# A change to a kernel

A Trainium2 kernel in raw Bass. Each change is traced through the code before it is run; then its result is given, and at the end why.

## The inputs

From the reference program:

~~~python
kernel_name = 'mk_cond_resid_d2_seqx_r4_b7c9f4'
_drawn_inputs = setup_inputs
def setup_inputs(seed: int=0):
    np.random.seed(seed)
    _w = jnp.asarray
    def _rec_inputs():
        import jax
        import jax.numpy as jnp
        _rk = jax.random.key(seed)
        x = -0.000125 + 0.9999 * jax.random.normal(jax.random.fold_in(_rk, 1), (32, 256, 256), jnp.float32)
        _lenS = 256 - jax.random.randint(jax.random.fold_in(_rk, 7), (32,), 0, max(1, 256 // 4) + 1, jnp.int32)
        _lenS2 = 256 - jax.random.randint(jax.random.fold_in(_rk, 8), (32,), 0, max(1, 256 // 4) + 1, jnp.int32)
        cond_1024 = 0.00782532 + 1.00527 * jax.random.normal(jax.random.fold_in(_rk, 11), (32, 256), jnp.float32)
        return (x, cond_1024)
    x, cond_1024 = _rec_inputs()
    def _L0_cond_setup():
        import jax, jax.numpy as jnp
        import numpy as np
        INV_SQRT2 = 0.7071067811865476
        key = jax.random.key(seed)
        k1, k2, k3, k4 = jax.random.split(key, 4)
        B, N, d = (8, 1024, 256)
        scale = 1.0 / np.sqrt(d)
        return {'v': jax.random.normal(k1, (B, N, d), dtype=jnp.float32), 'q_pool': jax.random.normal(k2, (B, d), dtype=jnp.float32), 'W1': jax.random.normal(k3, (d, d), dtype=jnp.float32) * scale, 'b1': jnp.zeros((d,), dtype=jnp.float32), 'W2': jax.random.normal(k4, (d, d), dtype=jnp.float32) * scale, 'b2': jnp.zeros((d,), dtype=jnp.float32)}
    _L0_cond_all = _L0_cond_setup()
    _L0_cond_in = {k: v for k, v in _L0_cond_all.items() if k in ('W1', 'b1', 'W2', 'b2')}
    del _L0_cond_all
    def _L1_cond_setup():
        import jax, jax.numpy as jnp
        import numpy as np
        N, T, D, H = (64, 128, 256, 256)
        key = jax.random.key(seed)
        k1, k2, k3, k4 = jax.random.split(key, 4)
        x = jax.random.normal(k1, (N, T, D), dtype=jnp.float32)
        h0 = jax.random.normal(k2, (N, H), dtype=jnp.float32)
        Wx = jax.random.normal(k3, (D, H), dtype=jnp.float32) / np.sqrt(D)
        Wh = jax.random.normal(k4, (H, H), dtype=jnp.float32) / np.sqrt(H)
        b = jnp.zeros((H,), dtype=jnp.float32)
        return {'x': x, 'h0': h0, 'Wx': Wx, 'Wh': Wh, 'b': b}
    _L1_cond_all = _L1_cond_setup()
    _L1_cond_in = {k: v for k, v in _L1_cond_all.items() if k in ('Wx', 'Wh', 'b')}
    del _L1_cond_all
    return {'x': x, 'cond_1024': cond_1024, 'L0_cond_W1': _L0_cond_in['W1'], 'L0_cond_b1': _L0_cond_in['b1'], 'L0_cond_W2': _L0_cond_in['W2'], 'L0_cond_b2': _L0_cond_in['b2'], 'L1_cond_Wx': _L1_cond_in['Wx'], 'L1_cond_Wh': _L1_cond_in['Wh'], 'L1_cond_b': _L1_cond_in['b']}
def setup_inputs(seed=0):
    import zlib
    import numpy as np
    out = dict(_drawn_inputs(seed))
    spreads = {'L0_cond_b1': (0.0, 0.8), 'L0_cond_b2': (0.0, 0.8), 'L1_cond_b': (0.0, 0.475)}
    factors = {}
    for name, (base, spread) in spreads.items():
        noise = np.random.default_rng([zlib.crc32(name.encode()), seed]).standard_normal(out[name].shape)
        drawn = base * np.exp(spread * noise) if base else spread * noise
        out[name] = jnp.asarray(drawn.astype(out[name].dtype))
    for name, factor in factors.items():
        out[name] = (out[name] * factor).astype(out[name].dtype)
    return out
~~~

## The kernel

This version passes the check below.

~~~python
from contextlib import ExitStack
import concourse.bass as bass
from concourse import mybir
F32 = mybir.dt.float32
BF16 = mybir.dt.bfloat16
ALU = mybir.AluOpType
ACT = mybir.ActivationFunctionType
P = 128
DMA = 16
def build(nc, x, w1_cond, w2, wx, wh, b_rows, out):
    CHUNKS, HALVES, N = x.shape[1:]
    D = HALVES * P
    B = w1_cond.shape[2] - D - 2
    CS = N // B
    T = CHUNKS * CS
    assert (B, D, T, CS) == (32, 256, 256, 16)
    TURN, PART = 8, 4
    TURNS = T // TURN
    with ExitStack() as ctx:
        def sb(name, shape, dt=F32):
            return ctx.enter_context(nc.sbuf_tensor(name, shape, dt))
        def sem(name):
            return ctx.enter_context(nc.semaphore(name))
        w1_t = sb("w1_t", [P, HALVES, D + B + 2])
        cond_t = w1_t[:, :, D:D + B]
        w2_t = sb("w2_t", [P, HALVES, D])
        wx_sb = sb("wx_sb", [P, HALVES, D])
        wh_sb = sb("wh_sb", [P, HALVES, D])
        half_b = sb("half_b", [P, HALVES, 2])
        ones = sb("ones", [P, P], BF16)
        b_parts = sb("b_parts", [P, D])
        table_t = sb("table_t", [P, 1])
        z = sb("z", [P, HALVES, B])
        tanh_z = sb("tanh_z", [P, HALVES, B])
        tanh_z2 = sb("tanh_z2", [P, HALVES, B])
        silu2 = sb("silu2", [P, HALVES, B])
        g_t = sb("g_t", [P, HALVES, B])
        x1 = sb("x1", [P, CHUNKS, HALVES, N])
        x_ring = sb("x_ring", [P, HALVES, TURN * B])
        h_ring = sb("h_ring", [P, HALVES, TURN * B])
        bank_e = [ctx.enter_context(nc.psum_tensor(f"bank_e{q}", [P, 512], F32)) for q in range(2)]
        bank_l = [[ctx.enter_context(nc.psum_tensor(f"bank_l{q}{e}", [P, 512], F32)) for e in range(2)]
                  for q in range(2)]
        gate_bank = [ctx.enter_context(nc.psum_tensor(f"gate_bank_{m}", [P, 512], F32)) for m in range(HALVES)]
        z_ps = [[gate_bank[m][:, 0:B] for m in range(HALVES)], [bank_l[1][m][:, 256:256 + B] for m in range(HALVES)]]
        idle_ps = bank_e[1][:, 256:512]
        def high_half(tile):
            return tile.bitcast(BF16).rearrange("p (n two) -> p n two", two=2)[:, :, 1]
        def z_of(s, m, steps=1):
            part, of = divmod(s, PART)
            return bank_l[part][of % 2][:, of // 2 * B:(of // 2 + steps) * B] if m else \
                bank_e[part][:, of * B:(of + steps) * B]
        b_loaded = sem("b_loaded")
        w1_loaded = [sem(f"w1_loaded_{k}") for k in range(HALVES)]
        w2_loaded = sem("w2_loaded")
        wx_loaded = sem("wx_loaded")
        wh_loaded = sem("wh_loaded")
        x_first_loaded = sem("x_first_loaded")
        x_loaded = [sem(f"x_loaded_{c}") for c in range(CHUNKS)]
        ones_ready = sem("ones_ready")
        b_cleared = sem("b_cleared")
        b_ready = sem("b_ready")
        half_b_ready = sem("half_b_ready")
        z1_product = sem("z1_product")
        z2_product = sem("z2_product")
        z_ready = sem("z_ready")
        tanh_z1_ready = sem("tanh_z1_ready")
        tanh_z2_ready = sem("tanh_z2_ready")
        silu_ready = sem("silu_ready")
        g_ready = sem("g_ready")
        first_input_ready = sem("first_input_ready")
        input_ready = [sem(f"input_ready_{q}") for q in range(2)]
        z_whole = [sem(f"z_whole_{m}") for m in range(HALVES)]
        h_ready = [[sem(f"h_ready_{s}{m}") for m in range(HALVES)] for s in range(TURN)]
        x1_ready = sem("x1_ready")
        out_ready = sem("out_ready")
        out_stored = sem("out_stored")
        STORES = [(c, 0, CS, (c + 1) * CS // 2) for c in range(CHUNKS - 1)]
        STORES += [(CHUNKS - 1, 0, 8, T // 2 - 4), (CHUNKS - 1, 8, 4, T // 2 - 2), (CHUNKS - 1, 12, 2, T // 2 - 1),
                   (CHUNKS - 1, 14, 1, T // 2), (CHUNKS - 1, 15, 1, T // 2 + 1)]
        FIRST = PART * B
        block = ctx.enter_context(nc.Block())
        @block.sync
        def _(sp):
            sp.dma_start(w1_t[:, 0, :], w1_cond[:, 0, :]).then_inc(w1_loaded[0], DMA)
            sp.dma_start(w2_t[:], w2).then_inc(w2_loaded, DMA)
            sp.dma_start(x1[:, 0, :, 0:FIRST], x[:, 0, :, 0:FIRST]).then_inc(x_first_loaded, DMA)
            sp.dma_start(wx_sb[:], wx).then_inc(wx_loaded, DMA)
            sp.dma_start(wh_sb[:], wh).then_inc(wh_loaded, DMA)
            sp.dma_start(x1[:, 0, :, FIRST:N], x[:, 0, :, FIRST:N]).then_inc(x_loaded[0], DMA)
            for c in range(1, CHUNKS):
                if c == 1:
                    sp.wait_ge(h_ready[6][1], 1)
                if c == 2:
                    sp.wait_ge(h_ready[0][1], 2)
                sp.dma_start(x1[:, c, :, :], x[:, c, :, :]).then_inc(x_loaded[c], DMA)
            for c, first, steps, count in STORES:
                sp.wait_ge(out_ready, count)
                cols = slice(first * B, (first + steps) * B)
                sp.dma_start(out[:, c, :, cols], x1[:, c, :, cols]).then_inc(out_stored, DMA)
            sp.wait_ge(out_stored, DMA * len(STORES))
        @block.gpsimd
        def _(pool):
            nc.gpsimd.memset(b_parts[:], 0.0).then_inc(b_cleared, 1)
        @block.scalar
        def _(act):
            act.dma_start(w1_t[:, 1, :], w1_cond[:, 1, :]).then_inc(w1_loaded[1], DMA)
            act.wait_ge(b_cleared, 1)
            act.dma_start(b_parts[32:97:32, :], b_rows).then_inc(b_loaded, DMA)
            act.wait_ge(ones_ready, 1)
            nc.scalar.activation(table_t[:], ones[:, 0:1], ACT.Tanh)
            act.wait_ge(half_b_ready, 1)
            for m in range(HALVES):
                act.wait_ge(z1_product, m + 1)
                nc.scalar.activation(tanh_z[:, m, :], z_ps[0][m], ACT.Tanh, bias=half_b[:, m, 0:1],
                                     scale=0.5).then_inc(tanh_z1_ready, 1)
                nc.scalar.activation(z[:, m, :], z_ps[0][m], ACT.Identity, bias=w1_t[:, m, D + B:D + B + 1])\
                    .then_inc(z_ready, 1)
            for m in range(HALVES):
                act.wait_ge(z2_product, m + 1)
                nc.scalar.activation(tanh_z2[:, m, :], z_ps[1][m], ACT.Tanh, bias=half_b[:, m, 1:2],
                                     scale=0.25).then_inc(tanh_z2_ready, 1)
            for t in range(T):
                s = t % TURN
                for m in range(HALVES):
                    act.wait_ge(z_whole[m], t + 1)
                    nc.scalar.activation(h_ring[:, m, s * B:(s + 1) * B], z_of(s, m), ACT.Tanh)\
                        .then_inc(h_ready[s][m], 1)
        @block.tensor
        def _(pe):
            def warm_up(n):
                for _ in range(n):
                    nc.tensor.matmul(idle_ps, ones[:], ones[:, 0:1].to_broadcast([P, 256]), start=True, stop=True)
            def by_columns(out, weights, moving, start=False, stop=False):
                for q in range(0, P, 32):
                    done = nc.tensor.matmul(out[q:q + 32], weights[:, q:q + 32], moving,
                                            start=start, stop=stop, skip_group_check=True)
                return done
            def keep_warm(n):
                for _ in range(n):
                    by_columns(idle_ps, ones[:], ones[:, 0:1].to_broadcast([P, 256]), start=True, stop=True)
            def gate_product(layer, k, m, w_t, operand):
                return by_columns(z_ps[layer][m], w_t[:, k, m * P:(m + 1) * P], operand[:, k, :],
                                  start=(k == 0), stop=(k == HALVES - 1))
            def lay_bias(s, steps, m, opens=True):
                by_columns(z_of(s, m, steps), high_half(b_parts[:, m * P:(m + 1) * P]), ones[:, 0:steps * B],
                           start=opens)
            def lay_input(s, steps, k, m):
                stride = 2 if m else 1
                moving = x_ring[:, k, :].rearrange("p (s b) -> p s b", b=B)[:, s:s + (steps - 1) * stride + 1:stride, :]
                return by_columns(z_of(s, m, steps).rearrange("p (s b) -> p s b", b=B), wx_sb[:, k, m * P:(m + 1) * P],
                                  moving)
            def recur(s, k, m, h, start=False):
                return by_columns(z_of(s, m), wh_sb[:, k, m * P:(m + 1) * P], h, start=start, stop=(k == HALVES - 1))
            pe.wait_ge(ones_ready, 1)
            warm_up(10)
            for m in range(HALVES):
                for k in range(HALVES):
                    if m == 0:
                        pe.wait_ge(w1_loaded[k], DMA)
                    done = gate_product(0, k, m, w1_t, cond_t)
                done.then_inc(z1_product, 1)
            keep_warm(2)
            pe.wait_ge(w2_loaded, DMA)
            for k in range(HALVES):
                pe.wait_ge(silu_ready, k + 1)
                for m in range(HALVES):
                    done = gate_product(1, k, m, w2_t, silu2)
                    if k == HALVES - 1:
                        done.then_inc(z2_product, 1)
            keep_warm(3)
            pe.wait_ge(wh_loaded, DMA)
            for m in range(HALVES):
                for k in range(HALVES):
                    recur(0, k, m, cond_t[:, k, :], start=(k == 0))
            pe.wait_ge(b_ready, 2)
            lay_bias(0, 4, 0, opens=False)
            lay_bias(0, 2, 1, opens=False)
            lay_bias(1, 2, 1)
            pe.wait_ge(wx_loaded, DMA)
            for m in range(HALVES):
                for k in range(HALVES):
                    if m == 0:
                        pe.wait_ge(first_input_ready, k + 1)
                    done = lay_input(0, 2 if m else 4, k, m)
                done.then_inc(z_whole[m], 1)
            for k in range(HALVES):
                lay_input(1, 2, k, 1)
            def fill(s, turn):
                if s == 1:
                    pe.wait_ge(input_ready[1], turn)
                    lay_bias(4, 4, 0)
                    lay_input(4, 4, 0, 0)
                if s == 2:
                    lay_input(4, 4, 1, 0)
                    lay_bias(4, 2, 1)
                if s == 3:
                    lay_input(4, 2, 0, 1)
                    lay_input(4, 2, 1, 1)
                    lay_bias(5, 2, 1)
                if s == 4:
                    lay_input(5, 2, 0, 1)
                    lay_input(5, 2, 1, 1)
                    lay_bias(0, 4, 0)
                if s == 5:
                    pe.wait_ge(input_ready[0], turn)
                    lay_input(0, 4, 0, 0)
                    lay_bias(0, 2, 1)
                    lay_input(0, 2, 0, 1)
                if s == 6:
                    lay_input(0, 4, 1, 0)
                    lay_input(0, 2, 1, 1)
                if s == 7:
                    lay_bias(1, 2, 1)
                    lay_input(1, 2, 0, 1)
                    lay_input(1, 2, 1, 1)
            with nc.Fori(1, TURNS + 1, engines=bass.OrderedEngineSet([pe.engine]), head_slot={pe.engine: 0}) as turn:
                for s in range(TURN):
                    fill(s, turn)
                    for k in range(HALVES):
                        pe.wait_ge(h_ready[s][k], turn)
                        for m in range(HALVES):
                            done = recur((s + 1) % TURN, k, m, h_ring[:, k, s * B:(s + 1) * B])
                            if k == HALVES - 1:
                                done.then_inc(z_whole[m], 1)
        @block.vector
        def _(dve):
            def steps_of(turn, part):
                first = (turn * TURN + part * PART) % CS * B
                return turn * TURN // CS, slice(first, first + PART * B)
            def scale(turn, part, in_place):
                c, cols = steps_of(turn, part)
                raw = x1[:, c, :, cols].rearrange("p k (s b) -> p k s b", b=B)
                ring = x_ring[:, :, part * PART * B:(part + 1) * PART * B].rearrange("p k (s b) -> p k s b", b=B)
                return nc.vector.tensor_tensor(raw if in_place else ring, raw,
                                               g_t[:].unsqueeze(2).to_broadcast([P, HALVES, PART, B]), ALU.mult)
            def scale_first(k):
                raw, ring = (a[:, k, 0:PART * B].rearrange("p (s b) -> p s b", b=B) for a in (x1[:, 0], x_ring))
                nc.vector.tensor_tensor(ring, raw, g_t[:, k, :].unsqueeze(1).to_broadcast([P, PART, B]), ALU.mult)\
                    .then_inc(first_input_ready, 1)
            def add_out(t, steps=2):
                c, cols = t // CS, slice(t % CS * B, (t % CS + steps) * B)
                s = t % TURN
                nc.vector.tensor_tensor(x1[:, c, :, cols], x1[:, c, :, cols], h_ring[:, :, s * B:(s + steps) * B],
                                        ALU.add).then_inc(out_ready, 1)
            nc.vector.memset(ones[:], 1.0).then_inc(ones_ready, 1)
            for k in range(HALVES):
                dve.wait_ge(w1_loaded[k], DMA)
            nc.vector.tensor_scalar(half_b[:], w1_t[:, :, D + B:], 0.5, None, ALU.mult)\
                .then_inc(half_b_ready, 1)
            for m in range(HALVES):
                dve.wait_ge(z_ready, m + 1)
                dve.wait_ge(tanh_z1_ready, m + 1)
                nc.vector.scalar_tensor_tensor(out=silu2[:, m, :], in0=tanh_z[:, m, :], scalar=1.0, in1=z[:, m, :],
                                               op0=ALU.add, op1=ALU.mult).then_inc(silu_ready, 1)
            dve.wait_ge(b_loaded, DMA)
            nc.vector.tensor_tensor(b_parts[64:97, :], b_parts[64:97, :], high_half(b_parts[64:97, :]), ALU.subtract)\
                .then_inc(b_ready, 1)
            dve.wait_ge(b_ready, 1)
            nc.vector.tensor_tensor(b_parts[96:97, :], b_parts[96:97, :], high_half(b_parts[96:97, :]), ALU.subtract)\
                .then_inc(b_ready, 1)
            dve.wait_ge(x_first_loaded, DMA)
            for m in range(HALVES):
                dve.wait_ge(tanh_z2_ready, m + 1)
                nc.vector.tensor_scalar(g_t[:, m, :], tanh_z2[:, m, :], 0.5, 2.5, ALU.mult, ALU.add)\
                    .then_inc(g_ready, 1)
                dve.wait_ge(g_ready, m + 1)
                scale_first(m)
            dve.wait_ge(x_loaded[0], DMA)
            scale(0, 1, in_place=False).then_inc(input_ready[1], 1)
            dve.wait_ge(first_input_ready, HALVES)
            scale(0, 0, in_place=True).then_inc(x1_ready, 1)
            dve.wait_ge(input_ready[1], 1)
            scale(0, 1, in_place=True).then_inc(x1_ready, 1)
            for turn in range(TURNS):
                for pair in range(TURN // 2):
                    t = turn * TURN + 2 * pair
                    if pair % 2 == 0:
                        dve.wait_ge(x1_ready, 2 * turn + pair // 2 + 1)
                    if t == T - 2:
                        dve.wait_ge(h_ready[TURN - 2][1], TURNS)
                        add_out(t, steps=1)
                        dve.wait_ge(h_ready[TURN - 1][0], TURNS)
                        dve.wait_ge(h_ready[TURN - 1][1], TURNS)
                        add_out(t + 1, steps=1)
                        break
                    dve.wait_ge(h_ready[2 * pair + 1][1], turn + 1)
                    add_out(t)
                    part = pair // 2
                    if turn + 1 < TURNS:
                        if pair == 0:
                            dve.wait_ge(x_loaded[(turn + 1) * TURN // CS], DMA)
                        if pair % 2 == 0:
                            scale(turn + 1, part, in_place=False).then_inc(input_ready[part], 1)
                        else:
                            dve.wait_ge(input_ready[part], turn + 1 + part)
                            scale(turn + 1, part, in_place=True).then_inc(x1_ready, 1)
                    elif pair == 0:
                        nc.vector.memset(x_ring[:, :, 0:PART * B], 0.0).then_inc(input_ready[0], 1)
def kernel(**inputs):
    import numpy as np
    import concourse.bacc as bacc
    from concourse.bass_utils import run_bass_kernel_spmd
    def halves_apart(a):
        return np.asarray(a).reshape(2, P, -1).transpose(1, 0, 2)
    steps, features = inputs["x"].shape[1:]
    x = np.transpose(inputs["x"], (2, 1, 0)).reshape(2, P, steps // 16, -1)
    gate_b = np.stack([inputs["L0_cond_b1"], inputs["L0_cond_b2"]], axis=1)
    w1_cond = np.concatenate([np.transpose(inputs["L0_cond_W1"]), np.transpose(inputs["cond_1024"]), gate_b], axis=1)
    b = np.asarray(inputs["L1_cond_b"])
    laid = {
        "x": x.transpose(1, 2, 0, 3),
        "w1_cond": halves_apart(w1_cond),
        "w2": halves_apart(np.transpose(inputs["L0_cond_W2"])),
        "wx": halves_apart(inputs["L1_cond_Wx"]),
        "wh": halves_apart(inputs["L1_cond_Wh"]),
        "b_rows": np.stack([b, b, b]),
    }
    nc = bacc.Bacc("TRN2", target_bir_lowering=False, num_devices=1)
    arrays, args = {}, []
    for name, a in laid.items():
        a = np.ascontiguousarray(a)
        arrays[f"in_{name}"] = a
        args.append(nc.dram_tensor(f"in_{name}", a.shape, mybir.dt.from_np(a.dtype), kind="ExternalInput").ap())
    args.append(nc.dram_tensor("out_dram", laid["x"].shape, F32, kind="ExternalOutput").ap())
    build(nc, *args)
    r = run_bass_kernel_spmd(nc, [arrays], core_ids=[0])
    made = r.results[0]["out_dram"].transpose(2, 0, 1, 3).reshape(features, steps, -1)
    return np.ascontiguousarray(np.transpose(made, (2, 1, 0)))
~~~

## The check

Each version is built for the chip and then run in the instruction-level simulator with its race detector on. The run must end, and the outputs must be finite and agree with the reference within bounds. A version can fail by a data race, a semaphore race, a deadlock, NaN or inf, wrong values, a read of memory that it has not written, or a refusal by the build. The simulator fills memory that was never written with NaN and refuses most reads of bytes that still belong to an earlier tile.

## Change 1, to the kernel above

~~~diff
--- before.py
+++ after.py
@@ -14,7 +14,7 @@
     CS = N // B
     T = CHUNKS * CS
     assert (B, D, T, CS) == (32, 256, 256, 16)
-    TURN, PART = 8, 4
+    TURN, PART = 4, 2
     TURNS = T // TURN
     with ExitStack() as ctx:
         def sb(name, shape, dt=F32):
@@ -48,8 +48,7 @@
             return tile.bitcast(BF16).rearrange("p (n two) -> p n two", two=2)[:, :, 1]
         def z_of(s, m, steps=1):
             part, of = divmod(s, PART)
-            return bank_l[part][of % 2][:, of // 2 * B:(of // 2 + steps) * B] if m else \
-                bank_e[part][:, of * B:(of + steps) * B]
+            return bank_l[part][of][:, 0:B] if m else bank_e[part][:, of * B:(of + steps) * B]
         b_loaded = sem("b_loaded")
         w1_loaded = [sem(f"w1_loaded_{k}") for k in range(HALVES)]
         w2_loaded = sem("w2_loaded")
@@ -88,11 +87,8 @@
             sp.dma_start(wx_sb[:], wx).then_inc(wx_loaded, DMA)
             sp.dma_start(wh_sb[:], wh).then_inc(wh_loaded, DMA)
             sp.dma_start(x1[:, 0, :, FIRST:N], x[:, 0, :, FIRST:N]).then_inc(x_loaded[0], DMA)
+            sp.wait_ge(h_ready[0][1], 2)
             for c in range(1, CHUNKS):
-                if c == 1:
-                    sp.wait_ge(h_ready[6][1], 1)
-                if c == 2:
-                    sp.wait_ge(h_ready[0][1], 2)
                 sp.dma_start(x1[:, c, :, :], x[:, c, :, :]).then_inc(x_loaded[c], DMA)
             for c, first, steps, count in STORES:
                 sp.wait_ge(out_ready, count)
@@ -122,6 +118,8 @@
                                      scale=0.25).then_inc(tanh_z2_ready, 1)
             for t in range(T):
                 s = t % TURN
+                if t >= TURN and t % 2 == 0:
+                    act.wait_ge(out_ready, t // 2 - 1)
                 for m in range(HALVES):
                     act.wait_ge(z_whole[m], t + 1)
                     nc.scalar.activation(h_ring[:, m, s * B:(s + 1) * B], z_of(s, m), ACT.Tanh)\
@@ -146,10 +144,8 @@
                 by_columns(z_of(s, m, steps), high_half(b_parts[:, m * P:(m + 1) * P]), ones[:, 0:steps * B],
                            start=opens)
             def lay_input(s, steps, k, m):
-                stride = 2 if m else 1
-                moving = x_ring[:, k, :].rearrange("p (s b) -> p s b", b=B)[:, s:s + (steps - 1) * stride + 1:stride, :]
-                return by_columns(z_of(s, m, steps).rearrange("p (s b) -> p s b", b=B), wx_sb[:, k, m * P:(m + 1) * P],
-                                  moving)
+                return by_columns(z_of(s, m, steps), wx_sb[:, k, m * P:(m + 1) * P],
+                                  x_ring[:, k, s * B:(s + steps) * B])
             def recur(s, k, m, h, start=False):
                 return by_columns(z_of(s, m), wh_sb[:, k, m * P:(m + 1) * P], h, start=start, stop=(k == HALVES - 1))
             pe.wait_ge(ones_ready, 1)
@@ -174,46 +170,38 @@
                 for k in range(HALVES):
                     recur(0, k, m, cond_t[:, k, :], start=(k == 0))
             pe.wait_ge(b_ready, 2)
-            lay_bias(0, 4, 0, opens=False)
-            lay_bias(0, 2, 1, opens=False)
-            lay_bias(1, 2, 1)
+            lay_bias(0, 2, 0, opens=False)
+            lay_bias(0, 1, 1, opens=False)
+            lay_bias(1, 1, 1)
             pe.wait_ge(wx_loaded, DMA)
             for m in range(HALVES):
                 for k in range(HALVES):
                     if m == 0:
                         pe.wait_ge(first_input_ready, k + 1)
-                    done = lay_input(0, 2 if m else 4, k, m)
+                    done = lay_input(0, 1 if m else 2, k, m)
                 done.then_inc(z_whole[m], 1)
             for k in range(HALVES):
-                lay_input(1, 2, k, 1)
+                lay_input(1, 1, k, 1)
             def fill(s, turn):
                 if s == 1:
                     pe.wait_ge(input_ready[1], turn)
-                    lay_bias(4, 4, 0)
-                    lay_input(4, 4, 0, 0)
+                    for m in range(HALVES):
+                        lay_bias(2, 2 - m, m)
+                        lay_input(2, 2 - m, 0, m)
+                        lay_input(2, 2 - m, 1, m)
                 if s == 2:
-                    lay_input(4, 4, 1, 0)
-                    lay_bias(4, 2, 1)
+                    lay_bias(3, 1, 1)
+                    lay_input(3, 1, 0, 1)
+                    lay_input(3, 1, 1, 1)
+                    lay_bias(0, 2, 0)
+                    pe.wait_ge(input_ready[0], turn)
+                    lay_input(0, 2, 0, 0)
                 if s == 3:
-                    lay_input(4, 2, 0, 1)
-                    lay_input(4, 2, 1, 1)
-                    lay_bias(5, 2, 1)
-                if s == 4:
-                    lay_input(5, 2, 0, 1)
-                    lay_input(5, 2, 1, 1)
-                    lay_bias(0, 4, 0)
-                if s == 5:
-                    pe.wait_ge(input_ready[0], turn)
-                    lay_input(0, 4, 0, 0)
-                    lay_bias(0, 2, 1)
-                    lay_input(0, 2, 0, 1)
-                if s == 6:
-                    lay_input(0, 4, 1, 0)
-                    lay_input(0, 2, 1, 1)
-                if s == 7:
-                    lay_bias(1, 2, 1)
-                    lay_input(1, 2, 0, 1)
-                    lay_input(1, 2, 1, 1)
+                    lay_input(0, 2, 1, 0)
+                    for at in range(PART):
+                        lay_bias(at, 1, 1)
+                        lay_input(at, 1, 0, 1)
+                        lay_input(at, 1, 1, 1)
             with nc.Fori(1, TURNS + 1, engines=bass.OrderedEngineSet([pe.engine]), head_slot={pe.engine: 0}) as turn:
                 for s in range(TURN):
                     fill(s, turn)
@@ -273,30 +261,34 @@
             dve.wait_ge(input_ready[1], 1)
             scale(0, 1, in_place=True).then_inc(x1_ready, 1)
             for turn in range(TURNS):
-                for pair in range(TURN // 2):
-                    t = turn * TURN + 2 * pair
-                    if pair % 2 == 0:
-                        dve.wait_ge(x1_ready, 2 * turn + pair // 2 + 1)
-                    if t == T - 2:
-                        dve.wait_ge(h_ready[TURN - 2][1], TURNS)
-                        add_out(t, steps=1)
-                        dve.wait_ge(h_ready[TURN - 1][0], TURNS)
-                        dve.wait_ge(h_ready[TURN - 1][1], TURNS)
-                        add_out(t + 1, steps=1)
-                        break
-                    dve.wait_ge(h_ready[2 * pair + 1][1], turn + 1)
-                    add_out(t)
-                    part = pair // 2
-                    if turn + 1 < TURNS:
-                        if pair == 0:
-                            dve.wait_ge(x_loaded[(turn + 1) * TURN // CS], DMA)
-                        if pair % 2 == 0:
-                            scale(turn + 1, part, in_place=False).then_inc(input_ready[part], 1)
-                        else:
-                            dve.wait_ge(input_ready[part], turn + 1 + part)
-                            scale(turn + 1, part, in_place=True).then_inc(x1_ready, 1)
-                    elif pair == 0:
-                        nc.vector.memset(x_ring[:, :, 0:PART * B], 0.0).then_inc(input_ready[0], 1)
+                t = turn * TURN
+                more = turn + 1 < TURNS
+                dve.wait_ge(h_ready[0 if turn else 1][1], turn + 1)
+                if more:
+                    if (t + TURN) % CS == 0:
+                        dve.wait_ge(x_loaded[(t + TURN) // CS], DMA)
+                    scale(turn + 1, 0, in_place=False).then_inc(input_ready[0], 1)
+                else:
+                    nc.vector.memset(x_ring[:, :, 0:PART * B], 0.0).then_inc(input_ready[0], 1)
+                dve.wait_ge(x1_ready, 2 * turn + 1)
+                dve.wait_ge(h_ready[1][1], turn + 1)
+                add_out(t)
+                if more:
+                    dve.wait_ge(input_ready[0], turn + 1)
+                    scale(turn + 1, 0, in_place=True).then_inc(x1_ready, 1)
+                dve.wait_ge(x1_ready, 2 * turn + 2)
+                if more:
+                    dve.wait_ge(h_ready[3][1], turn + 1)
+                    add_out(t + 2)
+                    scale(turn + 1, 1, in_place=False).then_inc(input_ready[1], 1)
+                    dve.wait_ge(input_ready[1], turn + 2)
+                    scale(turn + 1, 1, in_place=True).then_inc(x1_ready, 1)
+                else:
+                    dve.wait_ge(h_ready[2][1], TURNS)
+                    add_out(t + 2, steps=1)
+                    dve.wait_ge(h_ready[3][0], TURNS)
+                    dve.wait_ge(h_ready[3][1], TURNS)
+                    add_out(t + 3, steps=1)
 def kernel(**inputs):
     import numpy as np
     import concourse.bacc as bacc
~~~

### Trace

1. The diff, hunk by hunk.
- `TURN, PART = 4, 2`: TURNS becomes 64. `x_ring` and `h_ring` shrink to 4 slots, FIRST to 64 columns, `h_ready` to 4x2 semaphores.
- `z_of`: m=1 uses `bank_l[part][of][:, 0:B]`; m=0 uses `bank_e[part]` columns of*32.
- sync: one `wait_ge(h_ready[0][1], 2)` precedes all chunk loads c>=1.
- scalar: `act.wait_ge(out_ready, t // 2 - 1)` for even t>=4.
- `lay_input`: contiguous operand. Prologue and `fill` are rewritten for two-step parts.
- vector: the turn loop is rewritten.

2. Prologue banks. `z_ps[1]` is `bank_l[1][m][:, 256:288]`, and `idle_ps` is `bank_e[1][:, 256:512]`. `recur(0, k, m, cond, start=(k==0))` opens bank_e[0] and bank_l[0][0]. `lay_bias(0, 2, 0, opens=False)` reaches columns 0:64 of bank_e[0]: 0:32 accumulate, and 32:64 have clear bits, so they are overwritten. `lay_bias(0,1,1,opens=False)` adds to bank_l[0][0]; `lay_bias(1,1,1)` opens bank_l[0][1]. `lay_input(0, 2, k, 0)` and `lay_input(0, 1, k, 1)` complete step 0, with z_whole[0]=z_whole[1]=1. `lay_input(1,1,k,1)` completes the input of step 1, half 1. All seeded.

3. Shapes. `z_of(0,0,2)` is [P,64]; the moving operand `x_ring[:, k, 0:64]` matches. For m=1, steps is always 1 (`2 - m`), 32 columns. The bias operand `ones[:, 0:steps*B]` fits in 128 columns.

4. `fill` at turn 1, s=0: nothing is filled; h_ready[0][k]>=1, recur(1) into bank_e[0] 32:64 and bank_l[0][1]; z_whole=2. s=1: input_ready[1]>=1; `lay_bias(2,2,0)` opens bank_e[1], and `lay_bias(2,1,1)` opens bank_l[1][0]. Then h_ready[1], recur(2). s=2: `lay_bias(3,1,1)` opens bank_l[1][1]; `lay_bias(0,2,0)` opens bank_e[0]; recur(3). s=3: inputs of 0 half 0; bank_l[0][0] and bank_l[0][1]; recur(0). The banks of each step are filled before its recurrence.

5. Could PE write a bank while ScalarE reads it? At s=1, bank_e[1] was last read by tanh of step 3 of the previous turn. PE waited on h_ready[3][0] and [3][1] at the end of the previous turn, so that is closed. At s=2, bank_e[0] is read last by tanh of step 1, half 0; PE waited on h_ready[1][0]. bank_l[1][1] was read at step 3 of the previous turn. Meanwhile ScalarE at s=2 awaits z of step 2, in bank_e[1] and bank_l[1][0].
Recur(2) finished m=0 and m=1 before `fill(2)`, so tanh(2) runs during fill(2): bank_e[1] is read for m=0, bank_l[1][0] for m=1. fill(2) writes bank_l[1][1] and bank_e[0]. Disjoint.
At s=3, tanh(3) reads bank_e[1] and bank_l[1][1]; the fill writes bank_e[0], bank_l[0][0], bank_l[0][1]. Disjoint; bank_l[0][1] was read by tanh(1), awaited via h_ready[1][1].
At s=1, tanh(1) reads bank_e[0] and bank_l[0][1]; the fill writes bank_e[1] and bank_l[1][0]. Disjoint.

6. Within a step, recur order is k outer, m inner. The k=0 matmuls start after h_ready[s][0] while tanh(s, m=1) runs. That tanh reads bank_l[s part][of]. PE's m=0 target is step s+1's bank_e; the m=1 target is step s+1's bank_l, a different tensor from step s's. With `of` alternating and part changing every two steps, consecutive steps have different bank_l. At k=1, m=0 finishes, then z_whole[0] rises and tanh(s+1, 0) reads bank_e; PE goes on with bank_l for m=1. Separate. During k=0, m=0 for s=0, recur(1) writes bank_e[0], whose reader tanh(0,0) ended by h_ready[0][0]. Good.

7. Gate banks at the first use. bank_l[1][m] columns 256:288 were read by the `tanh_z2` activations. PE first reopens bank_l[1][0] in fill(1), after h_ready[1]'s precursor h_ready[0][1]>=1, later on the in-order ScalarE queue than those activations. Eight banks in total: 2+4+2. Idle matmuls on bank_e[1] end before `lay_bias(2,2,0)` on the same queue.

8. x_ring overwrite. Vector writes slots 0,1 for turn+1 after `h_ready[0 if turn else 1][1] >= turn+1`. PE reads slots 0,1 of the current turn's input in the prologue (turn 0) or in fill(3) of the preceding Fori trip. For turn=0: `lay_input(1,1,k,1)` precede recur(1), and h_ready[1][1]>=1 needs recur(1). Closed. For turn=1: the last read `lay_input(1,1,1,1)` is in fill(3) of trip 1, before recur(0) that raises z_whole for t=4; h_ready[0][1]>=2 follows. Closed, as the matmuls complete in order. Slots 2,3: read in fill(1) and fill(2) of trip turn+1; vector writes them after h_ready[3][1]>=turn+1, which follows recur(3) after fill(2). Closed.

9. x_ring reads by PE: input_ready[1] gets 1 from `scale(0,1,...)`; trip n needs n, and the vector turn n-1 raises it to n+1 for turn n. fill(1) of trip n reads x of turn n-1: increment number n. Right. input_ready[0]: trip n, fill(2) needs n; vector turn n-1 raises it to n, with x of turn n. At trip 64 the memset supplies it. Right; memset writes finite zeros.

10. Deadlock question: turn 0's vector waits on h_ready[1][1]>=1, which needs fill(1) only after recur(1); recur(1) is issued at s=0, so step 1 is done. Then input_ready[0]=1, needed by fill(2). Trip 2: h_ready[0][1]>=2 comes from recur(0) in trip 1. No cycle. The chunk loads wait on h_ready[0][1]>=2, t=4; x_loaded[1] is needed at turn 3 (t+4=16). Fine.
Can h_ready[0][1] or others skip? They are monotone counters.

11. ScalarE `out_ready >= t//2-1` at t=4 needs 1: add_out(0), which covers steps 0,1. h_ring slots 0,1 are overwritten at t=4,5. At t=6, 2: add_out(2). Progress: add_out(0) needs h_ready[1][1]>=1 and x1_ready>=1. add_out(2) needs h_ready[3][1]>=1, ahead of t=6. At turn 1, the vector first waits h_ready[0][1]>=2 (t=4), which needs out_ready 1, already raised. At t=252: 125; adds 0..124 cover up to turn 62 pair 0 (2*62+1=125). At t=254: 126. Both precede turn 63. Slot reuse by PE: h slot s at t+4 is ordered through PE's h_ready waits before z_whole.

12. x1 in-place scaling. Turn 0 x1 columns 0:64: `x_first_loaded`, FIRST=64. `steps_of(0,1)` covers 64:128, under x_loaded[0]. `scale(0,0)` in place after first_input_ready 2. In the loop, `scale(turn+1, 0, in_place=True)` follows `input_ready[0] >= turn+1`, a wait on the ring scale reading raw. x1_ready: two before the loop, then turn 0 makes 3 and 4; turn n waits 2n+1 and 2n+2. For n=1: 3 and 4. Right. Part 1: input_ready[1]>=turn+2, preloop gave 1, turn 0 gives 2. Right. `(t + TURN) % CS == 0` at t=12 waits x_loaded[1]; loads for other turns in the chunk are covered. Step 255 belongs to chunk 15.

13. add_out waits only h_ready[1][1], not h_ready[1][0] or h_ready[0]. ScalarE is a strict FIFO, and in-order completion lies behind that same inference: t=1's m=1 tanh waits z_whole[1]>=2, and PE's contribution came after h_ready[1-1] waits, so slot 0 is proven complete through PE. For slot 1's m=0, the tanh increments separately; h_ready[1][1] is a later instruction of the same queue. FIFO order makes the earlier done. The unusual last pair waits on [3][0] as well.

14. Out counts: adds total 2*63+1+2=129. STORES: chunk c needs (c+1)*8; the last chunk's 8 steps 0..7 need 124: turn 61 ends at t=247, adds 2*62=124. Next 4 steps: 126, turn 62. Next 2: 127; then 128, 129. Right. Last turn: x1_ready>=127 and 128; total 2+126=128. Right.

15. The last Fori trip: recur((3+1)%4) writes bank_e[0] and bank_l[0][0] after h_ready[3][k]>=64, raising z_whole to 65, unread. `h_ring` slot 3 is written. ScalarE's tanh(255) reads bank_e[1] and bank_l[1][1]. Finite.

16. Semaphore race question: DVE's wait h_ready[0][1]>=turn+1 while ScalarE could move on by more than one round? Increments come from one in-order engine; thresholds are exact counts. input_ready comes from DVE alone, out_ready too. The number of semaphores falls. The sync wait and b_parts path are untouched.

17. Bias: `lay_bias(0,2,0)` with start=True per 32-partition quadrant clears each written quadrant of bank_e[0]; column 32:64 is laid together. In fill(3), `lay_bias(at,1,1)` uses its own bank per step. No open group shares a bank: step 1 of the old turn is complete. At fill(2), bank_e[0] is not otherwise being accumulated.

18. The riskiest new access is ScalarE rewriting an h_ring slot that `add_out` reads, closed by `act.wait_ge(out_ready, t // 2 - 1)`. The ring rewrite at turn start is closed by `h_ready[0 if turn else 1][1]`. No fault was found; the forecast is that the version will pass, the residual risk lying in the detector's view of these indirect orders.

Verdict before the run: it passes the check (chance of passing: 88 in 100).

### Result

The version passed the check. It also gave the right result on a Trainium2 chip.

## Why change 1 passed

A near version failed with a data race:

~~~text
RaceCondition: Single-core race (core 0)
WRITE(x_ring) without proper synchronization with prior op READ(x_ring) which is PE instruction #110, but this WRITE is only synchronized with PE instructions through #106.
Prior Instruction I-1408 :  PE Matmult out=[dt.float32@bank_l01_set+49152:[[512, 32], [1, 32]]] in=[dt.float32@x_ring_set+32:[[256, 128], [1, 32]], dt.float32@wx_sb_set+224:[[512, 128], [1, 32]]] start_tensor_calc=False stop_tensor_calc=False tile_size=(128, 32) tile_position=(0, 96) 
[cut]
~~~

From that version to this one:

~~~diff
--- before.py
+++ after.py
@@ -145,5 +145,6 @@
                            start=opens)
             def lay_input(s, steps, k, m):
-                return by_columns(z_of(s, m, steps), wx_sb[:, k, m * P:(m + 1) * P], x_ring[:, k, s * B:(s + steps) * B])
+                return by_columns(z_of(s, m, steps), wx_sb[:, k, m * P:(m + 1) * P],
+                                  x_ring[:, k, s * B:(s + steps) * B])
             def recur(s, k, m, h, start=False):
                 return by_columns(z_of(s, m), wh_sb[:, k, m * P:(m + 1) * P], h, start=start, stop=(k == HALVES - 1))
@@ -263,5 +264,5 @@
                 t = turn * TURN
                 more = turn + 1 < TURNS
-                dve.wait_ge(h_ready[0][1], turn + 1)
+                dve.wait_ge(h_ready[0 if turn else 1][1], turn + 1)
                 if more:
                     if (t + TURN) % CS == 0:
~~~

The tightest spot is the first overwrite of `x_ring` slots 0 and 1, by `scale(turn + 1, 0, in_place=False)` in turn 0. In the prologue `z_whole[1]` is raised by the last matmul of step 0, and only afterwards does `lay_input(1, 1, k, 1)` read slot 1. `h_ready[0][1] >= 1` therefore says nothing about those reads.

The near version waited on exactly that. Its message names a PE read at `x_ring_set+32` into `bank_l01`, with `wx_sb_set+224` and tile position (0, 96): the last column group of `lay_input(1, 1, 0, 1)`. PE #110 is four past #106, the last instruction covered, which matches one `by_columns` call. The printed part of the message does not name the write, but the only line that differs in effect is the wait ahead of `scale(turn + 1, 0, in_place=False)`, and changing it for turn 0 removed the race.

`dve.wait_ge(h_ready[0 if turn else 1][1], turn + 1)` waits in turn 0 for the tanh of step 1. That tanh needs `z_whole[1] >= 2`, raised by `recur(1, ...)`, issued after the reads; the Trainium skill states that matmuls complete in program order. In later turns `h_ready[0][1]` suffices, because `fill(3)` reads slots 0 and 1 before the `recur` for step 0 of the next turn. The original kernel had the same late prologue read, protected by `dve.wait_ge(h_ready[2 * pair + 1][1], turn + 1)`, which for pair 0 waits on step 1.

The trace in hindsight. The forecast was right. Step 8 decided it, separating turn 0 from turn 1 and following the prologue read of slot 1 to `h_ready[1][1]`. Five steps hold false words. Step 8, "or in fill(3) of the preceding Fori trip": `fill(2)` also reads slots 0 and 1, by `lay_input(0, 2, 0, 0)`, but earlier on the same queue, so the argument from the last read stands. Step 16, "The sync wait and b_parts path are untouched": the sync waits were changed, as step 1 itself lists, from `h_ready[6][1]` and `h_ready[0][1]` inside the chunk loop to one `sp.wait_ge(h_ready[0][1], 2)` before it. Step 13, "add_out waits only h_ready[1][1]": from turn 1 on, the turn's first wait has already covered `h_ready[0][1]`. Step 15, "raising z_whole to 65": the prologue gives 1 and 64 trips of 4 give 256, so it ends at 257; that slip changes nothing, as the last value is unread. Step 17, "No open group shares a bank": for half 0, the columns 0:32 and 32:64 of `bank_e[0]` are open together, under one `start=True` of `lay_bias(0, 2, 0)`. The pass settles step 18's doubt about the detector accepting the indirect orders.

To carry over. When a ring is shrunk or a refill moved earlier, check for the first trip separately whether the awaited semaphore was raised before or after the prologue's last read of the slots being overwritten.
